# A change to a kernel

A Trainium2 kernel in raw Bass. Each change is traced through the code before it is run; then its result is given, and at the end why.

## The inputs

From the reference program:

~~~python
kernel_name = 'mk_macaron_d2_jaxref_r8_3435a4'
~~~

The reference program's inputs, by name, type and shape:

~~~text
L0_attn_x: float32 [16, 256, 128]
L0_attn_wq: float32 [128, 1024]
L0_attn_wk_down: float32 [128, 64]
L0_attn_wv_down: float32 [128, 64]
L0_attn_wk_up: float32 [32, 128]
L0_attn_wv_up: float32 [32, 128]
L0_attn_wo: float32 [1024, 128]
L0_ffn_router_w: float32 [8, 128]
L0_ffn_expert_fc: float32 [8, 128, 512]
L0_ffn_expert_proj: float32 [8, 128, 512]
L1_attn_Wq: float32 [128, 128]
L1_attn_Wk: float32 [128, 32]
L1_attn_Wv: float32 [128, 32]
L1_attn_Wo: float32 [128, 128]
L1_ffn_router_w: float32 [32, 128]
L1_ffn_router_bias: float32 [32]
L1_ffn_gate_w: float32 [32, 128, 128]
L1_ffn_up_w: float32 [32, 128, 128]
L1_ffn_down_w: float32 [32, 128, 128]
L1_ffn_sgate_w: float32 [512, 128]
L1_ffn_sup_w: float32 [512, 128]
L1_ffn_sdown_w: float32 [128, 512]
~~~

## The kernel

This version passes the check below. Parts that the changes do not touch are left out, as marked.

~~~python
import numpy as np
import concourse.bass as bass
from concourse import mybir
from contextlib import ExitStack
F32, F16, BF16, I32, U32 = (mybir.dt.float32, mybir.dt.float16, mybir.dt.bfloat16, mybir.dt.int32,
                            mybir.dt.uint32)
ALU = mybir.AluOpType
ACT = mybir.ActivationFunctionType
AX = mybir.AxisListType
P = 128
D = 128
TOKENS = 4096
NT = TOKENS // P
GT = 4
NG = NT // GT
# ... lines 16 to 23 left out
        self.tag, self.E, self.K, self.J, self.H, self.parts = tag, E, K, J, H, parts
        self.tiles = NT // parts
        self.ET = E * self.tiles
        self.HC = H // P
        blocks = TOKENS * K // P // parts + E - 1
        self.part_steps = -(-blocks // J)
        self.part_steps += -self.part_steps % 4
        self.part_blocks = self.part_steps * J
        self.steps, self.blocks = self.part_steps * parts, self.part_blocks * parts
        self.YC = 0.5
        self.slot = [g % 4 for g in range(NG)] if K == 1 else [0, 1, 0, 1, 0, 1, 2, 3]
        self.turn = [self.slot[:g].count(u) for g, u in enumerate(self.slot)]
L0 = Moe("top1", E=8, K=1, J=2, H=512, parts=2)
L1 = Moe("top4", E=32, K=4, J=4, H=128, parts=2)
AREA_WORDS = 15360
SC = 4
EARLY = 4
# ... lines 41 to 44 left out
PHASES = ["moe0", "attn0", "moe0", "moe1", "attn1", "moe1"]
class Signal:
    def __init__(self, sem):
        self.sem, self.base = sem, 0
    def at(self, n):
        return self.sem, n + self.base
def stepped(eng, first, last, body, unroll=4):
# ... lines 52 to 59 left out
def wait(eng, signal, n):
    if not is_static(n) or n > 0:
        eng.wait_ge(*signal.at(n))
def build(nc, a, out, phases=None):
    phases = phases or PHASES
    ctx = ExitStack()
    with ctx:
        def sb(name, shape, dt):
            return ctx.enter_context(nc.sbuf_tensor(name, shape, dt))
        def signal(name):
            return Signal(ctx.enter_context(nc.semaphore(name)))
        X = sb("X", [P, NT * D], F32)
# ... lines 72 to 74 left out
        FC = [sb(f"FC{i}", [P, L0.E * 512], F16) for i in range(2)]
        PJ = sb("PJ", [P, L0.E * 512], F32)
# ... lines 77 to 85 left out
        TRI = sb("TRI", [P, P], F16)
        ONES = sb("ONES", [P, P], F16)
# ... lines 88 to 104 left out
        W4 = sb("W4", [P, NT, 4], F32)
        ZERO = sb("ZERO", [P, GT * D], F32)
        AREA = sb("AREA", [P, AREA_WORDS], F32)
        area_at = [0]
        def area(shape, dt, start=None):
            if start is not None:
                area_at[0] = start
            n = int(np.prod(shape))
            words = n if dt == F32 else -(-n // 2)
            v = AREA[:, area_at[0]:area_at[0] + words]
            area_at[0] += words
            assert area_at[0] <= AREA_WORDS
            v = v if dt == F32 else v.bitcast(dt)
            if len(shape) == 2:
                v = v.rearrange("p (a b) -> p a b", b=shape[1])
            if len(shape) == 3:
# ... lines 121 to 129 stand in the diff
        *OH, MH = (route_buffer(F16) for _ in range(5))
        route_own = (LG, EX, CUM, SLOT, PICK, OH, MH)
        LG = area([L0.E * NT], F32, 0)
# ... lines 133 to 138 stand in the diff
        HA = area([1024], F32)
        HF = area([2, 1024], F32)
# ... lines 141 to 146 stand in the diff
                          HF.rearrange("p a b -> p (a b)")]}
        QS = area([3, 2048], F16, 0)
# ... lines 149 to 164 left out
        OTB0 = area([512], F16)
        KS = XNH.rearrange("p (b v k) -> p b v k", v=KV, k=256)
        WST0 = PF[:, :, :].rearrange("p a b -> p (a b)")
# ... lines 168 to 191 stand in the diff
            return PS[:, b:b + n, :].rearrange("p b c -> p (b c)")
        query_rows = nc.dram_tensor("query_rows", [2, 2, P, KV * 256], F16, kind="Internal").ap()
        for L in (L0, L1):
# ... lines 195 to 204 left out
        ln_stat, ln_step = (signal("ln_" + n) for n in ("statistics", "steps"))
        ln_norm, ln_hi = signal("ln_normed"), signal("ln_hi")
        ln_tr = signal("ln_transposed")
        ln_xt = signal("ln_xt_ready")
# ... lines 209 to 214 left out
        sh_gu, sh_silu, sh_h, sh_y, sh_add = (signal(n) for n in (
# ... lines 216 to 218 left out
        bl_tr, bl_xhi, bl_xt, bl_up, bl_act, bl_h, bl_dn, bl_y, bl_st = (signal(n) for n in (
            "block_transposed", "block_x_hi", "block_xt", "block_up", "block_act", "block_hidden", "block_down",
            "block_y", "block_stored"))
        cb_got, cb_add = ([signal(f"combine_gathered{u}") for u in range(4)],
                                    [signal(f"combine_added{u}") for u in range(4)])
        cb_step = signal("combine_steps")
        cb_tile = [signal(f"last_group_gathered{j}") for j in range(GT)]
        cb_tstep = signal("last_group_steps")
# ... lines 227 to 242 left out
            sp.dma_start(BIAS[:, :], a["bias"]).then_inc(bias_loaded.sem, 16)
# ... lines 244 to 280 left out
        def split_vector(dve, first, last):
            for n, (src, hi, lo, m) in list(enumerate(splits))[first:last]:
                dve.wait_ge(*w_hi.at(n + 1))
                nc.vector.scalar_tensor_tensor(out=lo, in0=STG[:, n % 3, :m], scalar=SW, in1=hi,
                                               op0=ALU.mult, op1=ALU.subtract).then_inc(w_lo.sem, 1)
        class Chain:
            def __init__(self, eng, sig, n=0):
                self.eng, self.sig, self.n = eng, sig, n
            def __call__(self, ins):
                self.n += 1
# ... lines 291 to 299 stand in the diff
        def ln_base(k):
            for sig, n in LN_COUNTS.items():
                sig.base = k * n
            logits.base = NG * len([ph for ph in phases[:k] if ph in ("moe0", "moe1")])
        def ln_scales(link, t0, t1):
# ... lines 305 to 327 left out
        def ln_center(dve, g):
            for j in range(GT):
                t = g * GT + j
                ins = nc.vector.tensor_scalar(XN[:, t * D:(t + 1) * D], X[:, t * D:(t + 1) * D],
                                              MEAN[:, t:t + 1], RSTD[:, t:t + 1], ALU.subtract, ALU.mult)
            ins.then_inc(ln_norm.sem, 1)
        def centered(dve, g):
            for j in range(GT):
                t = g * GT + j
                ins = nc.vector.tensor_scalar(XN[:, t * D:(t + 1) * D], X[:, t * D:(t + 1) * D],
                                              MEAN[:, t:t + 1], RSTD[:, t:t + 1], ALU.subtract, ALU.mult)
                if j < GT - 1:
                    yield
            ins.then_inc(ln_norm.sem, 1)
            yield
        def ln_transpose(pe, g, at=0, by=2):
            pe.wait_ge(*ln_norm.at(g + 1))
            wait(pe, ln_xt, g + 1 - by)
            for j in range(GT):
                t = g * GT + j
                ins = nc.tensor.transpose(banks(at + g % by)[:, j * P:(j + 1) * P], XN[:, t * D:(t + 1) * D], IDF[:, :])
            ins.then_inc(ln_tr.sem, 1)
        def ln_half(act, g, at=0, by=2):
            act.wait_ge(*ln_tr.at(g + 1))
            nc.scalar.activation(XT[:, g * 2 * GC:g * 2 * GC + GC], banks(at + g % by), ACT.Copy
                                 ).then_inc(ln_hi.sem, 1)
        def ln_rest(dve, g, at=0, by=2):
            dve.wait_ge(*ln_hi.at(g + 1))
            nc.vector.tensor_tensor(XT[:, g * 2 * GC + GC:(g + 1) * 2 * GC], banks(at + g % by),
                                    XT[:, g * 2 * GC:g * 2 * GC + GC], ALU.subtract).then_inc(ln_xt.sem, 1)
        def ln_logits(pe, L, g, bank=None):
            pe.wait_ge(*ln_xt.at(g + 1))
# ... lines 360 to 366 left out
        def ln_vector(dve, first, link, g0=0):
            if first:
                with dve.Fori(0, NG) as g:
# ... lines 370 to 376 stand in the diff
                if g > g0:
                    ln_rest(dve, g - 1)
            ln_rest(dve, NG - 1)
        def ln_scalar(act, g0=0):
            for g in range(g0, NG):
                ln_half(act, g)
        def ln_tensor(pe, L, g0=0):
            if L:
                pe.wait_ge(*w_lo.at(FIRST if L is L0 else len(splits)))
# ... lines 386 to 392 left out
        def route_tensor(pe, L, parts):
            for q in parts:
                positions(pe, L, q)
                block_row(pe, q)
# ... lines 397 to 403 stand in the diff
        def block_row(pe, q):
            pe.wait_ge(*rt_bex.at(q + 1))
            wait(pe, rt_tab, q)
            nc.tensor.transpose(banks(6)[0:1, 0:P], BEX[:, :], IDF[:, :]).then_inc(rt_brow.sem, 1)
# ... lines 408 to 417 left out
        def block_table(dve, L, q):
            dve.wait_ge(*rt_brow.at(q + 1))
# ... lines 420 to 426 stand in the diff
            lg = LG[:, :ET].rearrange("p (t e) -> p t e", e=E)
            ex = EX[:, :ET].rearrange("p (t e) -> p t e", e=E)
# ... lines 429 to 519 left out
            if L is L1:
                def per_tile(buf):
# ... lines 522 to 528 stand in the diff
                yield from link(nc.vector.tensor_tensor(w4, w4, per_tile(ZSUM), ALU.mult))
                yield from link(nc.vector.reduce_sum(zs, w4, axis=AX.X))
# ... lines 531 to 536 left out
        def route_scalar(act, L, parts):
            if L is L1:
                for q in parts:
# ... lines 540 to 546 stand in the diff
            nc.gpsimd.tensor_tensor(SPARE[0:1, :], HALFNEG[0:1, 0:1], HALFNEG[0:1, 0:1], ALU.add)
        def keep_step(pool, q, chunk, sent_ahead):
            if q == 0 and chunk in (2, 3, 11):
                pool.wait_ge(*ln_xt.at(6))
# ... lines 551 to 556 left out
        def send_rows(L, n):
            t = n // L.K
            return nc.gpsimd.indirect_dma_start(
                out=L.xs[t // L.tiles], out_offset=bass.IndirectOffsetOnAxis(ap=ROWS[L.tag][:, n:n + 1], axis=0),
                in_=XN[:, t * D:(t + 1) * D], in_offset=None).then_inc(dp_sent[t // L.tiles].sem, 16)
        def dispatch_pool(pool, L, sent_ahead):
            pool.wait_ge(*filled[L.tag].at(16 * ZERO_PIECES[L.tag]))
            for n in range(4 * AHEAD if sent_ahead else 0, NT * L.K):
# ... lines 565 to 569 left out
                send_rows(L, n)
# ... lines 571 to 578 stand in the diff
            pe.wait_ge(*w_lo.at(len(splits)))
            pe.wait_ge(*w_down.at(48))
            pe.wait_ge(*rt_step.at(route_steps(L1) // 2 + 1))
            def up(g, j):
                wait(pe, sh_h, g * SC + j - 1)
# ... lines 584 to 587 left out
            def down(g):
                wait(pe, sh_h, g * SC + SC)
                wait(pe, sh_tc, g)
                for j in range(SC):
                    ins = nc.tensor.matmul(banks(4), SD[:, j * D:(j + 1) * D], HS[:, g % 2, j * GC:(j + 1) * GC],
                                           start=j == 0, stop=j == SC - 1)
                ins.then_inc(sh_t.sem, 1)
            def turned(g):
                wait(pe, sh_tc, g + 1)
                wait(pe, sh_add, g)
                for t in range(GT):
                    ins = nc.tensor.transpose(banks(7)[:, t * D:(t + 1) * D], turned_rows[:, t * P:(t + 1) * P],
# ... lines 600 to 606 stand in the diff
                        down(g - 1)
# ... lines 608 to 624 stand in the diff
                    for g in early + late:
                        ln_transpose(pe, g, 5)
# ... lines 627 to 631 left out
        def shared_scalar(act, half, k=None):
            def columns(g):
                wait(act, sh_t, g + 1)
                wait(act, sh_y, g)
                nc.scalar.activation(turned_rows, banks(4), ACT.Copy).then_inc(sh_tc.sem, 1)
# ... lines 637 to 643 stand in the diff
                    nc.scalar.activation(HA[:, (j % 2) * GC:(j % 2 + 1) * GC], banks(j % 2), ACT.Silu,
# ... lines 645 to 656 stand in the diff
                    for g in early + late:
                        ln_half(act, g, 5)
# ... lines 659 to 662 left out
        def shared_add(dve, g):
            dve.wait_ge(*sh_y.at(g + 1))
            x = X[:, bass.ds(g * GC, GC)]
            nc.vector.scalar_tensor_tensor(out=x, in0=banks(7), scalar=L1.YC, in1=x,
                                           op0=ALU.mult, op1=ALU.add).then_inc(sh_add.sem, 1)
        def shared_group_vector(dve, g, between=None):
            for j in range(SC):
# ... lines 670 to 672 left out
                nc.vector.scalar_tensor_tensor(out=HS[:, g % 2, j * GC:(j + 1) * GC], in0=banks(2 + j % 2),
                                               scalar=1.0 / (SX * SW), in1=HA[:, (j % 2) * GC:(j % 2 + 1) * GC],
# ... lines 675 to 681 stand in the diff
            dve.wait_ge(*bias_loaded.at(16))
            dve.wait_ge(*logits.at(NG))
            steps, due = route_part(dve, L1, 1, link, banks(3)[:, :L1.ET], due=SC), [0]
            next(steps)
            def between(n):
                for _ in range(5):
# ... lines 688 to 694 stand in the diff
            assert link.n == route_steps(L1)
        def blocks_sync(sp, L):
            sp.wait_ge(*rt_step.at(route_steps(L)))
            sp.wait_ge(*dp_sent[0].at(16 * L.tiles * L.K))
# ... lines 699 to 760 left out
            def down(s, u, ex):
                for j in range(L.J):
                    for w in down_weights(ex, j):
                        pe.lower_ap(w, for_matmul_weights=False)
                pe.wait_ge(*bl_h.at(s + 1))
                if not (is_static(s) and s < 2):
                    pe.wait_ge(*bl_y.at(s - 1))
                v = u % 2
                for j in range(L.J):
                    for c, w in enumerate(down_weights(ex, j)):
                        hc = (j * L.HC + c) * P
                        ins = nc.tensor.matmul(banks(6 + v)[:, j * D:(j + 1) * D], HF[:, v, hc:hc + P], w,
                                               start=c == 0, stop=c == L.HC - 1)
                ins.then_inc(bl_dn.sem, 1)
# ... lines 775 to 828 left out
            def down(s, u):
                ex = experts(u)
                weights = [WD[:, bass.ds(ex[j], D)] for j in range(L.J)]
                for w in weights:
                    pe.lower_ap(w, for_matmul_weights=False)
                pe.wait_ge(*bl_h.at(s + 1))
                if not (is_static(s) and s < 2):
                    pe.wait_ge(*bl_y.at(s - 1))
                for j, w in enumerate(weights):
                    ins = nc.tensor.matmul(banks(6 + u % 2)[:, j * D:(j + 1) * D],
                                           activations(u)[:, j * P:(j + 1) * P], w, start=True, stop=True)
                ins.then_inc(bl_dn.sem, 1)
# ... lines 841 to 955 left out
        def blocks_vector(dve, L, last):
# ... lines 957 to 961 left out
            def step(s, u):
# ... lines 963 to 971 left out
                nc.vector.scalar_tensor_tensor(out=HF[:, v, :HCOL], in0=banks(2 + 2 * v, 2), scalar=1.0 / (SX * SW),
                                               in1=HA[:, :HCOL], op0=ALU.mult, op1=ALU.mult).then_inc(bl_h.sem, 1)
# ... lines 974 to 976 left out
            if L.parts == 2:
                for s in range(L.part_steps, L.steps):
                    step(s, s % 4)
                    n = s - L.part_steps
                    if L is L1 and n % 6 > 1 and n > 6:
                        combine_rounds(dve, L, n // 6 - 1, last, [n % 6 - 2])
                    if L is L0 and n % 2 == 1 and n > 3:
# ... lines 984 to 1001 stand in the diff
                        out=slots[L.tag][u][:, c * D:(c + 1) * D], out_offset=None, in_=L.ys[g * GT // L.tiles],
                        in_offset=bass.IndirectOffsetOnAxis(ap=ROWS[L.tag][:, g * GK + c:g * GK + c + 1], axis=0)
                    ).then_inc(got.sem, 16)
                    if L is L0 and c == 3 and g < NG // 2:
                        pool.wait_ge(*got.at(16 * (L.turn[g] * GK + c + 1)))
        def combine_rounds(dve, L, g, last, rounds):
            u, GK = L.slot[g], GT * L.K
            if 0 in rounds:
                dve.wait_ge(*cb_got[u].at((L.turn[g] + 1) * (16 * GK)))
                dve.wait_ge(*sh_add.at(g + 1))
# ... lines 1012 to 1071 left out
        def combine_vector(dve, L, k, link, nxt):
            last = not k
# ... lines 1074 to 1078 left out
            if L is L0:
                for g in range(0, NG, 2):
# ... lines 1081 to 1093 left out
                    if nxt == "moe1" and g + 2 == NG // 2:
                        dve.wait_ge(*bl_dn.at(L0.steps))
                        ahead(L0, 1)
                        route_vector(dve, L1, [0])
                        ahead(L0, -1)
# ... lines 1099 to 1104 stand in the diff
                    for n in early:
                        ln_center(dve, n)
# ... lines 1107 to 1136 left out
        def combine_tensor(pe, k, L, nxt):
            ln_base(k)
            for g in range(0, NG, 2):
# ... lines 1140 to 1146 left out
                if nxt == "moe1" and g + 2 == NG // 2:
                    pe.wait_ge(*bl_y.at(L0.steps))
# ... lines 1149 to 1151 left out
        bl_st = [bl_st, signal("block_stored1")]
        (b_w, b_cst, b_whi, b_wlo, b_pstep, b_proj, b_rope, b_v, b_pack, b_ktr, b_kt, b_q1tr, b_q1,
         b_m, b_q2tr, b_q2, b_oc, b_vt, b_on, b_otr, b_ot, b_y, b_oadd, b_nstep, b_rstep, b_s, b_max, b_st,
         b_exp, b_pv) = (signal("attn1_" + n) for n in (
             "weights", "constants", "weights_hi", "weights_lo", "pack_steps", "projected", "rotated",
             "v_copied", "packed", "k_transposed", "k_copied", "q_transposed", "q_copied", "max_written",
# ... lines 1158 to 1164 stand in the diff
             "weights", "constants", "weight_products", "weights_hi", "weights_lo", "k_products", "k_hi", "k_lo",
# ... lines 1166 to 1536 left out
        def tile_turns(eng, turn):
            for c in range(-5, NT + 3):
# ... lines 1539 to 1550 stand in the diff
            yield 18
            ln_rest(dve, 0, 7, 1)
# ... lines 1553 to 1559 stand in the diff
            yield
            yield from centered(dve, 3)
            yield 21
            ln_rest(dve, 3, 7, 1)
            yield 22
            dve.wait_ge(*bias_loaded.at(16))
# ... lines 1566 to 1572 stand in the diff
            if c == SCORED:
                pe.wait_ge(*b_on.at(c - 1))
                for g in range(NG // 2):
                    ln_logits(pe, L1, g, 7)
# ... lines 1577 to 1589 stand in the diff
                pe.wait_ge(*rt_step.at(1))
            if c == TOTALS:
# ... lines 1592 to 1598 stand in the diff
                route_exp(act, 0, g - 2)
        def attn1_sync(sp):
            for dst, name in ((WST, "aqkv"), (AOF, "awo"),
# ... lines 1602 to 1608 stand in the diff
            nc.gpsimd.memset(LNSP, LOGSP).then_inc(b_cst.sem, 1)
            nc.gpsimd.memset(V32, 0.0).then_inc(b_cst.sem, 1)
            pool.wait_ge(*b_cst.at(7))
# ... lines 1612 to 1617 stand in the diff
                wait(pool, b_ktr, t)
# ... lines 1619 to 1621 left out
                nc.gpsimd.tensor_copy(KP[:, :, :, 16:24], k8).then_inc(b_pstep.sem, 1)
                wait(pool, b_pstep, 2 * t + 1)
                nc.gpsimd.tensor_tensor(KP[:, :, :, 8:16], k8, KP[:, :, :, 0:8], ALU.subtract
                                        ).then_inc(b_pack_k.sem, 1)
            def pack_q(i, c):
# ... lines 1627 to 1632 left out
                nc.gpsimd.tensor_copy(qp[:, :, 8:16], q8).then_inc(b_pstep.sem, 1)
                wait(pool, b_pstep, 2 * t + 2)
                nc.gpsimd.tensor_tensor(qp[:, :, 16:24], q8, qp[:, :, 0:8], ALU.subtract).then_inc(b_pack.sem, 1)
            def turn(i, c):
# ... lines 1637 to 1643 stand in the diff
                    attn1_step(pool, n // 4)
                send_rows(L1, n)
        def attn1_step(pool, chunk):
            if chunk < 9:
                pool.wait_ge(*b_exp.at(min(4 * (NT - 5) + 5 * chunk // 2, 4 * NT)))
            else:
                pool.wait_ge(*b_oadd.at(NT + chunk - 10))
# ... lines 1651 to 1658 stand in the diff
                wait(pe, b_kt, (i * 4 + c // 2) * 2 + 2)
# ... lines 1660 to 1678 left out
            def values(i, c, n):
# ... lines 1680 to 1682 left out
                wait(pe, b_oc, t)
# ... lines 1684 to 1690 stand in the diff
                t = i * 8 + c
# ... lines 1692 to 1704 left out
            def q_four(c, sig):
# ... lines 1706 to 1708 left out
                ins.then_inc(sig.sem, 1)
            def turn(i, c):
                t = i * 8 + c
                for g in range(4):
# ... lines 1713 to 1718 left out
# ... lines 1719 to 1725 stand in the diff
                        wait(pe, b_q2, t + 1)
                        q_four(c + 1, b_q2tr)
                    if g == 0 and tile_exists(i, c - 3):
                        wait(pe, b_on, t - 2)
                        wait(pe, b_rope, t + 5 if tile_exists(i, c + 4) else NT)
# ... lines 1731 to 1734 left out
                    if g == 1 and tile_exists(i, c + 4):
                        wait(pe, b_pack_k, t + 5)
# ... lines 1737 to 1740 left out
                        for n in range(2):
                            ins = nc.tensor.transpose(bank1[:, n * P:(n + 1) * P],
                                                      KP[:, 2 * n:2 * n + 2, :, :].rearrange("p g r c -> p (g r c)"),
# ... lines 1744 to 1750 stand in the diff
# ... lines 1751 to 1753 left out
                    if g == 2 and tile_exists(i, c + 3):
# ... lines 1755 to 1759 left out
# ... lines 1760 to 1766 stand in the diff
            def exp(i, c, g):
                n = 4 * (i * 8 + c) + g
# ... lines 1769 to 1775 stand in the diff
                wait(act, b_pv, 4 * t + 4)
                wait(act, b_vt, t)
                nc.scalar.activation(OS, banks(6), ACT.Copy).then_inc(b_oc.sem, 1)
            def turn(i, c):
                t = i * 8 + c
# ... lines 1781 to 1787 stand in the diff
# ... lines 1788 to 1802 left out
                    if g == 3 and tile_exists(i, c + 3):
                        wait(act, b_q1tr, t + 4)
                        wait(act, b_s, 4 * t + 8)
                        nc.scalar.activation(QT1[:, (c + 3) % 2, :], bank1[:, 0:512], ACT.Copy
# ... lines 1807 to 1814 stand in the diff
                    if due[0] > c:
                        return
                    due[0] = max(due[0], next(ahead_steps, NT + 9) or 0)
            dve.wait_ge(*b_whi.at(1))
            nc.vector.scalar_tensor_tensor(out=AW[1], in0=WST, scalar=SW, in1=AW[0], op0=ALU.mult,
                                           op1=ALU.subtract).then_inc(b_wlo.sem, 1)
            dve.wait_ge(*b_cst.at(9))
# ... lines 1822 to 1842 left out
            def turn(i, c):
# ... lines 1844 to 1849 left out
                for g in range(4):
# ... lines 1851 to 1860 left out
                    if g == 1 and tile_exists(i, c - 3):
                        wait(dve, b_y, t - 2)
                        x = X[:, bass.ds((t - 3) * D, D)]
                        nc.vector.scalar_tensor_tensor(out=x, in0=banks(0)[:, 352:480], scalar=1.0 / SX, in1=x,
                                                       op0=ALU.mult, op1=ALU.add).then_inc(b_oadd.sem, 1)
                    if g == 2 and tile_exists(i, c - 2):
# ... lines 1867 to 1878 stand in the diff
        ATTN1_COUNTS.update({s: 4 * NT for s in (b_s, b_max, b_st, b_exp, b_pv)})
# ... lines 1880 to 1895 left out
        def counts(ph):
            c = {}
            if ph in ("moe0", "moe1"):
                c.update(moe_counts(L0 if ph == "moe0" else L1))
            if ph == "attn0":
                c.update(ATTN0_COUNTS)
            if ph == "attn1":
                c.update(ATTN1_COUNTS)
            return c
# ... lines 1905 to 1910 left out
        def each_phase(run):
            for s in every:
                s.base = 0
# ... lines 1914 to 1922 stand in the diff
                        ready = None
                if ph == "attn0":
                    ready = [(a_add.sem, a_add.base)]
                if ph == "attn1":
                    ready = [(b_oadd.sem, b_oadd.base)]
# ... lines 1928 to 1930 left out
        def _(sp):
            setup_sync(sp)
            def run(ph, ready, n, nxt):
# ... lines 1934 to 1937 left out
                if nxt == "attn0":
                    attn0_weights_sync(sp)
# ... lines 1940 to 1946 stand in the diff
        @block.gpsimd
        def _(pool):
            setup_pool(pool)
            def run(ph, ready, n, nxt):
# ... lines 1951 to 1957 stand in the diff
# ... lines 1958 to 1960 left out
        def _(act):
# ... lines 1962 to 2113 left out
~~~

## The check

Each version is built for the chip and then run in the instruction-level simulator with its race detector on. The run must end, and the outputs must be finite and agree with the reference within bounds. A version can fail by a data race, a semaphore race, a deadlock, NaN or inf, wrong values, a read of memory that it has not written, or a refusal by the build. The simulator fills memory that was never written with NaN and refuses most reads of bytes that still belong to an earlier tile. The race detector takes semaphore waits and drains, with what follows from them, as order. Queue order serves between TensorE's matmuls and transposes, except in the row-tile case below; on another engine it does not order a compute instruction's write after an earlier compute instruction's read, whatever the distance. It also counts as data races, when nothing orders them, two engines on one PSUM bank and 32-partition quadrant, reads included; two matmuls from different row tiles of one tiling mode into one bank and quadrant; and two Pool instructions in which different Q7 cores both read or both write the same 16 partitions, the cores being counted from each operand's start partition. A wait on an engine's compute instruction covers its earlier compute instructions. Most reads of SBUF or PSUM bytes last written under another tensor's name are refused, padding included.

## Change 1, to the kernel above

~~~diff
--- before.py
+++ after.py
@@ -121,9 +121,9 @@
                 v = v.rearrange("p (a b c) -> p a b c", b=shape[1], c=shape[2])
             return v
         route_at = [0]
-        def route_buffer(dt):
+        def route_buffer(dt, home=PJ):
             words = L1.ET if dt == F32 else L1.ET // 2
-            v = PJ[:, route_at[0]:route_at[0] + words]
+            v = home[:, route_at[0]:route_at[0] + words]
             route_at[0] += words
             return v if dt == F32 else v.bitcast(dt)
         LG, EX, CUM, SLOT, PICK = (route_buffer(F32) for _ in range(5))
@@ -133,6 +133,9 @@
         EX, CUM, SLOT, PICK = (area([L0.ET], F32) for _ in range(4))
         *OH, MH = (area([L0.ET], F16) for _ in range(5))
         ROUTE = {L0.tag: (LG, EX, CUM, SLOT, PICK, OH, MH), L1.tag: route_own}
+        beside_attn1 = [False]
+        def route_buffers(L):
+            return ROUTE_LATE if L is L1 and beside_attn1[0] else ROUTE[L.tag]
         XG = area([4, 4 * D], F32, 0)
         XTF = area([2, 4 * P], F32)
         XTB = XTF.rearrange("p a b -> p (a b)").bitcast(F16).rearrange("p (a b) -> p a b", a=2)
@@ -141,6 +144,10 @@
         HS = area([2, SC * GC], F32)
         YS = area([2, 4 * D], F32)
         YG = area([2 * GT * 4 * D], F32)
+        route_at[0] = 0
+        LG, EX, CUM, SLOT, PICK = (route_buffer(F32, YG) for _ in range(5))
+        *OH, MH = (route_buffer(F16, YG) for _ in range(5))
+        ROUTE_LATE = (LG, EX, CUM, SLOT, PICK, OH, MH)
         turned_rows = XTF[:, 0, :]
         slots = {"top1": [YG[:, u * GT * D:(u + 1) * GT * D] for u in range(4)],
                  "top4": [YG[:, :GT * 4 * D], YG[:, GT * 4 * D:], XG.rearrange("p a b -> p (a b)"),
@@ -168,24 +175,29 @@
         WQT, WOH, WKS, WVS, WUK, WUV = (WST0[:, c:c + n] for c, n in (
             (0, 1024), (1024, 1024), (2048, 192), (2240, 64), (2304, 32), (2336, 512)))
         MASKF = PB0[0][:, :, :].rearrange("p a b -> p (a b)")[:, 0:1024].bitcast(F32)
-        AW = [area([352], F16, 0), area([352], F16)]
+        QP = [area([16, 32], F16, 2048 if n == 0 else None) for n in range(4)]
+        KT = area([4, 2, 2 * P], F16)
+        assert area_at[0] <= 4096
+        V32 = area([8, 4, 32], F32, 6144)
+        KP = area([4, 2, 32], F16)
+        LNSP = area([1], F32)
+        AW = [area([352], F16), area([352], F16)]
         AOF = area([D], F32)
         COS, SIN = (area([2, 160], F32) for _ in range(2))
-        LNSP = area([1], F32)
         RT = area([2, 160], F32)
         RF = area([2, 160], F32)
-        QP = [area([16, 32], F16) for _ in range(4)]
-        KP = area([4, 2, 32], F16)
-        KT = area([4, 2, 2 * P], F16)
-        V32 = area([8, 4, 32], F32)
         QT1, QT2 = (area([2, 512], F16) for _ in range(2))
         MX = area([2, 16], F32)
-        PF1 = [area([4, 1024], F32) for _ in range(2)]
-        OS = area([4 * P], F32)
+        assert area_at[0] <= 10240
+        OS = area([4 * P], F32, 10240)
         ON = area([16, 8], F32)
         RC = area([16], F32)
         OT = area([P], F32)
-        WST = PF1[0][:, 0, 0:352]
+        assert area_at[0] <= 11264
+        WST = FC[0][:, :].bitcast(F32)[:, 0:352]
+        def exponentials(c, g):
+            home = PJ[:, g * 1024:(g + 1) * 1024]
+            return home if c % 2 else FC[g // 2][:, :].bitcast(F32)[:, g % 2 * 1024:(g % 2 + 1) * 1024]
         STG = area([3, 2048], F32, 7680)
         PS = ctx.enter_context(nc.psum_tensor("PS", [P, 8, 512], F32))
         def banks(b, n=1):
@@ -291,9 +303,9 @@
                 ins.then_inc(self.sig.sem, 1)
                 yield
                 self.eng.wait_ge(*self.sig.at(self.n))
-        def statistics(tile):
+        def statistics(tile, sig=None):
             return nc.vector.bn_stats(STAT[:, bass.ds(tile, 1), :].rearrange("p a b -> p (a b)"),
-                                      X[:, bass.ds(tile * D, D)]).then_inc(ln_stat.sem, 1)
+                                      X[:, bass.ds(tile * D, D)]).then_inc((sig or ln_stat).sem, 1)
         def ahead(L, sign):
             for sig in (rt_step, rt_choice, rt_pos, rt_bex, rt_brow, rt_tab, rt_row):
                 sig.base += sign * moe_counts(L)[sig]
@@ -370,7 +382,7 @@
                     for j in range(GT):
                         statistics(g * GT + j)
             dve.wait_ge(*consts.at(CONSTS))
-            dve.wait_ge(*ln_stat.at(NT))
+            dve.wait_ge(*(b_stat.at(0) if g0 else ln_stat.at(NT)))
             scaled(link, g0 * GT, NT)
             for g in range(g0, NG):
                 ln_center(dve, g)
@@ -397,7 +409,7 @@
         def positions(pe, L, q):
             pe.wait_ge(*rt_choice.at(q + 1))
             wait(pe, rt_row, q)
-            MH, n = ROUTE[L.tag][-1], L.ET
+            MH, n = route_buffers(L)[-1], L.ET
             nc.tensor.matmul(banks(5)[:, :n], TRI[:, :], MH[:, :n], start=True, stop=True)
             nc.tensor.matmul(banks(6)[:, :n], ONES[:, :], MH[:, :n], start=True, stop=True
                              ).then_inc(rt_pos.sem, 1)
@@ -420,7 +432,7 @@
             nc.vector.tensor_copy(BTAB[0:1, q * L.part_blocks:(q + 1) * L.part_blocks],
                                   banks(6)[0:1, 0:L.part_blocks]).then_inc(rt_tab.sem, 1)
         def route_part(dve, L, q, link, got, beside=None, due=None):
-            LG, EX, CUM, SLOT, PICK, OH, MH = ROUTE[L.tag]
+            LG, EX, CUM, SLOT, PICK, OH, MH = route_buffers(L)
             E, K, ET, TQ = L.E, L.K, L.ET, L.tiles
             T0 = q * TQ
             tq = slice(T0, T0 + TQ)
@@ -522,7 +534,7 @@
                     return buf[:, tq].unsqueeze(2).to_broadcast([P, TQ, 4])
                 w4, zs = W4[:, tq, :], ZSUM[:, tq]
                 if due:
-                    yield NG * SC
+                    yield 2 * NG * SC
                 dve.wait_ge(*rt_exp.at(2 * q + 2))
                 yield from link(nc.vector.reduce_sum(zs, ex, axis=AX.X))
                 yield from link(nc.vector.reciprocal(zs, zs))
@@ -540,7 +552,7 @@
                     for n in range(2):
                         route_exp(act, q, n)
         def route_exp(act, q, n):
-            v = W4[:, q * L1.tiles:(q + 1) * L1.tiles, :] if n else ROUTE[L1.tag][1]
+            v = W4[:, q * L1.tiles:(q + 1) * L1.tiles, :] if n else route_buffers(L1)[1]
             act.wait_ge(*rt_shift.at(2 * q + n + 1))
             nc.scalar.activation(v, v, ACT.Exp).then_inc(rt_exp.sem, 1)
         def carry_wait():
@@ -571,8 +583,12 @@
                 if L is L0 and q == 1 and n % 4 == 3:
                     pool.wait_ge(*dp_sent[q].at(16 * (n % (L.tiles * L.K) + 1)))
         def shared_groups(half, group):
-            for g in range(half * NG // 2, (half + 1) * NG // 2):
+            for g in range(NG // 2, NG) if half else range(early_groups()):
                 group(g)
+        def early_groups():
+            return NG // 2 if beside_attn1[0] else NG
+        def starts(g):
+            return g == 0 or g == early_groups()
         TAIL = [([0], []), ([1], [2]), ([3], [4]), ([5], [])]
         TAIL_END = [6, 7]
         def shared_tensor(pe, half, k=None):
@@ -600,7 +616,7 @@
                                               IDF[:, :])
                 ins.then_inc(sh_y.sem, 1)
             def group(g):
-                later = g % (NG // 2) != 0
+                later = not starts(g)
                 for j in range(SC):
                     up(g, j)
                     if j == 1 and later:
@@ -608,17 +624,21 @@
                 if later:
                     turned(g - 1)
             if half == 0:
-                for g in range(NG // 2):
+                for g in range(early_groups()):
                     group(g)
                     if g == 0:
                         positions(pe, L1, 1)
-                block_row(pe, 1)
-                down(NG // 2 - 1)
-                turned(NG // 2 - 1)
+                    if g == NG // 2 - 1:
+                        block_row(pe, 1)
+                down(early_groups() - 1)
+                turned(early_groups() - 1)
                 return
             pe.wait_ge(*bl_y.at(L1.steps))
             if k:
                 ln_base(k)
+                for g in range(NG // 2):
+                    ln_transpose(pe, g, 5)
+                return
             for i, (early, late) in enumerate(TAIL):
                 group(NG // 2 + i)
                 if k:
@@ -637,7 +657,7 @@
             def group(g):
                 for j in range(SC):
                     n = g * SC + j
-                    if j == 3 and g % (NG // 2) != 0:
+                    if j == 3 and not starts(g):
                         columns(g - 1)
                     act.wait_ge(*sh_gu.at(n + 1))
                     wait(act, sh_h, n - 1)
@@ -645,12 +665,15 @@
                                          scale=1.0 / (SX * SW)).then_inc(sh_silu.sem, 1)
             if half == 0:
                 shared_groups(0, group)
-                columns(NG // 2 - 1)
+                columns(early_groups() - 1)
                 route_scalar(act, L1, [1])
                 return
             act.wait_ge(*bl_h.at(L1.steps))
             if k:
                 ln_base(k)
+                for g in range(NG // 2):
+                    ln_half(act, g, 5)
+                return
             for i, (early, late) in enumerate(TAIL):
                 group(NG // 2 + i)
                 if k:
@@ -675,7 +698,7 @@
                                                op0=ALU.mult, op1=ALU.mult).then_inc(sh_h.sem, 1)
                 if between:
                     between(n + 1)
-            if g % (NG // 2) != 0:
+            if not starts(g):
                 shared_add(dve, g - 1)
         def shared_vector(dve):
             link = Chain(dve, rt_step, route_steps(L1) // 2)
@@ -688,7 +711,7 @@
                     if due[0] <= n:
                         due[0] = max(due[0], next(steps) or 0)
             shared_groups(0, lambda g: shared_group_vector(dve, g, between))
-            shared_add(dve, NG // 2 - 1)
+            shared_add(dve, early_groups() - 1)
             for _ in steps:
                 pass
             block_table(dve, L1, 1)
@@ -984,18 +1007,20 @@
                         combine_group(dve, L, (n - 5) // 2, last)
                 if L is L1:
                     combine_group(dve, L, NG // 2 - 1, last)
-        def combine_pool(pool, L):
+        def combine_pool(pool, L, first, last):
             GK = GT * L.K
-            for g in range(NG):
-                if g * GT % L.tiles == 0:
-                    for u in range(2):
-                        pool.wait_ge(*bl_st[u].at(8 * L.part_steps * (g * GT // L.tiles + 1)))
+            for n in range(first, last):
+                g, c = divmod(n, GK)
+                if c == 0:
+                    if g * GT % L.tiles == 0:
+                        for u in range(2):
+                            pool.wait_ge(*bl_st[u].at(8 * L.part_steps * (g * GT // L.tiles + 1)))
+                    wait(pool, cb_add[L.slot[g]], L.turn[g])
                 u = L.slot[g]
-                wait(pool, cb_add[u], L.turn[g])
-                for c in range(GK):
+                if L is L1 or L is L0:
                     if L is L1 and g < NG // 2 and c % 4 == 0 and 4 * g + c // 4 > 2:
                         pool.wait_ge(*bl_h.at(L.part_steps + 3 * (4 * g + c // 4 - 2) // 2))
-                    if L is L1 and g > max(EARLY, NG // 2) and c == 0:
+                    if L is L1 and g > NG // 2 and c == 0 and early_groups() < NG:
                         pool.wait_ge(*sh_h.at(SC * g))
                     got = cb_tile[c // L.K] if L is L1 and g == NG - 1 else cb_got[u]
                     nc.gpsimd.indirect_dma_start(
@@ -1099,6 +1124,12 @@
                 return
             if k:
                 scales(0, NT // 2)
+                for g in range(NG // 2):
+                    ln_center(dve, g)
+                    if g > 0:
+                        ln_rest(dve, g - 1, 5)
+                ln_rest(dve, NG // 2 - 1, 5)
+                return
             for i, (early, late) in enumerate(TAIL):
                 g = NG // 2 + i
                 if k:
@@ -1158,7 +1189,7 @@
              "q_max_transposed", "q_max_copied", "values_copied", "values_turned", "values_normed",
              "values_transposed", "values_t_copied", "output", "added", "norm_steps", "rotation_steps",
              "scores_by_query", "max", "scores_by_key", "exp", "values"))
-        b_pack_k = signal("attn1_k_packed")
+        b_pack_k, b_stat = signal("attn1_k_packed"), signal("attn1_statistics")
         (a_w, a_cst, a_prod, a_whi, a_wlo, a_k, a_khi, a_klo, a_v, a_vhi, a_vlo, a_q, a_qhi, a_qlo, a_s, a_max,
          a_s0, a_max0, a_mt, a_mc, a_st, a_ex, a_phi, a_plo, a_pv, a_rc, a_on, a_ohi, a_olo, a_ot, a_oc,
          a_out, a_add) = (signal("attn0_" + n) for n in (
@@ -1539,12 +1570,54 @@
                 turn(0, c)
         AHEAD = 11
         SLOT_STEPS = (4, 4, 4, 4)
-        TURNED = {17: 0, 18: 1, 19: 2, 20: 3}
+        ADDED = {4: -1, 5: 3, 6: 7, 7: 11}
+        TURNED = {4: 4, 7: 5, 11: 6, 14: 7, 17: 0, 18: 1, 19: 2, 20: 3}
+        NEXT_LAYER = 16
         SCORED, TOTALS, POSITIONS, STEPS_TO_TOTALS = 21, 23, 24, 8
-        def route_ahead(dve, ln_link):
+        def group_added(dve, g):
+            L, u, GK = L1, L1.slot[g], GT * L1.K
+            y = slots[L.tag][u]
+            dve.wait_ge(*sh_add.at(g + 1))
+            if g < NG - 1:
+                dve.wait_ge(*cb_got[u].at((L.turn[g] + 1) * (16 * GK)))
+            for k in range(L.K):
+                for j in range(GT):
+                    if g == NG - 1 and k == 0:
+                        dve.wait_ge(*cb_tile[j].at(16 * L.K))
+                    if k > 0 and j == 0:
+                        dve.wait_ge(*(cb_step.at(g * 3 + k) if g < NG - 1 else cb_tstep.at(k * GT)))
+                    t, c = g * GT + j, j * L.K + k
+                    x = X[:, t * D:(t + 1) * D]
+                    ins = nc.vector.scalar_tensor_tensor(out=x, in0=y[:, c * D:(c + 1) * D],
+                                                         scalar=W4[:, t, k:k + 1], in1=x,
+                                                         op0=ALU.mult, op1=ALU.add)
+                    if g == NG - 1 and k < L.K - 1:
+                        ins.then_inc(cb_tstep.sem, 1)
+                    if j < GT - 1:
+                        yield
+                if k == L.K - 1:
+                    ins.then_inc(cb_add[u].sem, 1)
+                elif g < NG - 1:
+                    ins.then_inc(cb_step.sem, 1)
+                yield
+            dve.wait_ge(*cb_add[u].at(L.turn[g] + 1))
+            for j in range(GT):
+                statistics(g * GT + j)
+                yield
+        def route_ahead(dve, ln_link, k):
+            for g in range(NG // 2, NG):
+                yield ADDED[g]
+                yield from group_added(dve, g)
+                dve.wait_ge(*ln_stat.at((g + 1) * GT))
+                yield from ln_scales(ln_link, g * GT, (g + 1) * GT)
+                yield from centered(dve, g)
+                yield [c for c in TURNED if TURNED[c] == g][0] + 1
+                ln_rest(dve, g, 7, 1)
+                yield
+            ln_base(k)
             rt_link = Chain(dve, rt_step)
             yield 15
-            dve.wait_ge(*ln_stat.at(12))
+            dve.wait_ge(*b_stat.at(12))
             yield from ln_scales(ln_link, 0, 12)
             for g in range(3):
                 yield from centered(dve, g)
@@ -1553,7 +1626,7 @@
             yield 19
             ln_rest(dve, 1, 7, 1)
             yield
-            dve.wait_ge(*ln_stat.at(16))
+            dve.wait_ge(*b_stat.at(16))
             yield from ln_scales(ln_link, 12, 16)
             yield 20
             ln_rest(dve, 2, 7, 1)
@@ -1566,7 +1639,8 @@
             dve.wait_ge(*logits.at(NG // 2))
             yield from route_part(dve, L1, 0, rt_link, banks(7), (TOTALS + 1, POSITIONS + 1))
             assert rt_link.n == route_steps(L1) // 2
-        def route_ahead_tensor(pe, c):
+        def route_ahead_tensor(pe, c, k):
+            ln_base(k if c >= NEXT_LAYER else k - 1)
             if c in TURNED:
                 pe.wait_ge(*b_on.at(c - 1))
                 ln_transpose(pe, TURNED[c], 7, 1)
@@ -1577,13 +1651,14 @@
             if c == TOTALS:
                 pe.wait_ge(*b_on.at(c - 1))
                 pe.wait_ge(*rt_choice.at(1))
-                nc.tensor.matmul(banks(7), ONES[:, :], ROUTE[L1.tag][-1], start=True, stop=True
+                nc.tensor.matmul(banks(7), ONES[:, :], route_buffers(L1)[-1], start=True, stop=True
                                  ).then_inc(rt_tot.sem, 1)
             if c == POSITIONS:
                 pe.wait_ge(*b_on.at(c - 1))
-                nc.tensor.matmul(banks(7), TRI[:, :], ROUTE[L1.tag][-1], start=True, stop=True
+                nc.tensor.matmul(banks(7), TRI[:, :], route_buffers(L1)[-1], start=True, stop=True
                                  ).then_inc(rt_pos.sem, 1)
-        def route_ahead_read(pe, c):
+        def route_ahead_read(pe, c, k):
+            ln_base(k if c >= NEXT_LAYER else k - 1)
             if c in TURNED:
                 pe.wait_ge(*ln_xt.at(TURNED[c] + 1))
             if c == SCORED:
@@ -1592,7 +1667,8 @@
                 pe.wait_ge(*rt_step.at(STEPS_TO_TOTALS))
             if c == POSITIONS:
                 pe.wait_ge(*rt_read.at(1))
-        def route_ahead_scalar(act, c, g):
+        def route_ahead_scalar(act, c, g, k):
+            ln_base(k if c > NEXT_LAYER else k - 1)
             if c - 1 in TURNED and g == 0:
                 ln_half(act, TURNED[c - 1], 7, 1)
             if c == TOTALS + 1 and g > 1:
@@ -1602,7 +1678,9 @@
                               (COS[:, :, :], "acos"), (SIN[:, :, :], "asin")):
                 sp.dma_start(dst, a[name]).then_inc(b_w.sem, 16)
         def attn1_pool(pool):
-            pool.wait_ge(*ln_norm.at(NG))
+            pool.wait_ge(*ln_norm.at(NG // 2))
+            for u in range(2):
+                pool.wait_ge(*bl_st[u].at(8 * L1.steps))
             for q in QP:
                 nc.gpsimd.memset(q[:, :, :], 0.0).then_inc(b_cst.sem, 1)
             nc.gpsimd.memset(KP[:, :, :, :], 0.0).then_inc(b_cst.sem, 1)
@@ -1612,6 +1690,12 @@
             nc.gpsimd.memset(KP[:, :, :, 24], MSCALE).then_inc(b_cst.sem, 1)
             nc.gpsimd.memset(V32[:, :, :, 8], 1.0).then_inc(b_cst.sem, 1)
             pool.wait_ge(*b_cst.at(9))
+            gathered = [NT * L1.K // 2]
+            def gathers(n):
+                upto = min(gathered[0] + n, NT * L1.K)
+                combine_pool(pool, L1, gathered[0], upto)
+                gathered[0] = upto
+            gathers(8)
             def pack_k(i, c):
                 t = i * 8 + c
                 wait(pool, b_rope, t + 1)
@@ -1637,7 +1721,9 @@
                 if tile_exists(i, c + 4):
                     pack_k(i, c + 4)
                     pack_q(i, c + 4)
+                    gathers(4)
             tile_turns(pool, turn)
+            assert gathered[0] == NT * L1.K
             pool.wait_ge(*rt_row.at(1))
             for n in range(4 * AHEAD):
                 if n % 4 == 0:
@@ -1651,8 +1737,7 @@
         def attn1_tensor(pe, k):
             pe.wait_ge(*b_wlo.at(1))
             pe.wait_ge(*b_cst.at(9))
-            pe.wait_ge(*ln_xt.at(NG))
-            ln_base(k)
+            pe.wait_ge(*ln_xt.at(NG // 2))
             def scores(i, c, g):
                 t = i * 8 + c
                 wait(pe, b_q1, t + 1)
@@ -1684,7 +1769,7 @@
                 for g in range(4):
                     at = odd * 512 + k * 256
                     ins = nc.tensor.matmul(banks(6)[32 * g:32 * (g + 1), odd * 256:(odd + 1) * 256],
-                                           V32[:, (c // 2 * 2 + k) % 8, g, :], PF1[c % 2][:, g, at:at + 256],
+                                           V32[:, (c // 2 * 2 + k) % 8, g, :], exponentials(c, g)[:, at:at + 256],
                                            start=k == 0, stop=k == 1)
                 ins.then_inc(b_pv.sem, 1)
             def values_turned(i, c):
@@ -1719,7 +1804,7 @@
                     if g == 3 and tile_exists(i, c - 1):
                         values(i, c - 1, 3)
                     if g == 3:
-                        route_ahead_tensor(pe, c)
+                        route_ahead_tensor(pe, c, k)
                     if g == 0 and tile_exists(i, c + 1):
                         wait(pe, b_m, t + 2)
                         wait(pe, b_q1, t + 3 if tile_exists(i, c + 2) else NT)
@@ -1744,7 +1829,7 @@
                                                       IDH[:, :])
                         ins.then_inc(b_ktr.sem, 1)
                     if g == 1 and tile_exists(i, c - 2):
-                        route_ahead_read(pe, c - 1)
+                        route_ahead_read(pe, c - 1, k)
                         values_turned(i, c - 2)
                     if g == 1 and tile_exists(i, c - 3):
                         wait(pe, b_ot, t - 2)
@@ -1760,7 +1845,8 @@
                         q_four(c + 3, b_q1tr)
             tile_turns(pe, turn)
         def attn1_scalar(act, k):
-            ln_base(k)
+            for u in range(2):
+                act.wait_ge(*bl_st[u].at(8 * L1.steps))
             act.wait_ge(*b_w.at(64))
             nc.scalar.activation(AW[0], WST, ACT.Copy, scale=SW).then_inc(b_whi.sem, 1)
             act.wait_ge(*b_cst.at(9))
@@ -1769,7 +1855,7 @@
                 wait(act, b_st, n + 1)
                 if tile_exists(i, c - 2):
                     wait(act, b_pv, 4 * (i * 8 + c) - 4)
-                nc.scalar.activation(PF1[c % 2][:, g, :], banks(4, 2), ACT.Exp, bias=LNSP[:, 0:1],
+                nc.scalar.activation(exponentials(c, g), banks(4, 2), ACT.Exp, bias=LNSP[:, 0:1],
                                      scale=SCALE1).then_inc(b_exp.sem, 1)
             def values_copy(i, c):
                 t = i * 8 + c
@@ -1781,7 +1867,7 @@
                 for g in range(4):
                     if tile_exists(i, c):
                         exp(i, c, g)
-                    route_ahead_scalar(act, c, g)
+                    route_ahead_scalar(act, c, g, k)
                     if g == 0 and tile_exists(i, c - 2):
                         values_copy(i, c - 2)
                     if g == 0 and tile_exists(i, c - 3):
@@ -1807,8 +1893,7 @@
                                              ).then_inc(b_q1.sem, 1)
             tile_turns(act, turn)
         def attn1_vector(dve, last, k, ln_link):
-            ln_base(k)
-            ahead_steps, due = route_ahead(dve, ln_link), [NT]
+            ahead_steps, due = route_ahead(dve, ln_link, k), [NT]
             due[0] = next(ahead_steps)
             def between(c, n):
                 for _ in range(n):
@@ -1867,12 +1952,12 @@
                         norm(i, c - 2)
                     if g == 3 and not last and tile_exists(i, c - 3):
                         wait(dve, b_oadd, t - 2)
-                        statistics(t - 3)
+                        statistics(t - 3, b_stat)
                     if g == 3 and tile_exists(i, c + 5):
                         rope(i, c + 5)
             tile_turns(dve, turn)
             assert next(ahead_steps, NT) == NT
-        ATTN1_COUNTS = {b_w: 64, b_cst: 9, b_whi: 1, b_wlo: 1, b_pack_k: NT, b_pstep: 2 * NT}
+        ATTN1_COUNTS = {b_w: 64, b_cst: 9, b_whi: 1, b_wlo: 1, b_pack_k: NT, b_pstep: 2 * NT, b_stat: NT}
         ATTN1_COUNTS.update({s: NT for s in (b_proj, b_rope, b_v, b_pack, b_ktr, b_kt, b_q1tr, b_q1, b_m,
                                              b_q2tr, b_q2, b_on, b_otr, b_ot, b_y, b_oadd, b_nstep, b_rstep)})
         ATTN1_COUNTS.update({s: NT for s in (b_oc, b_vt)})
@@ -1914,9 +1999,16 @@
             ready = [(x_loaded.sem, 16)]
             for n, ph in enumerate(phases):
                 ln_base(n)
+                beside_attn1[0] = "attn1" in phases[:n + 1]
                 run(ph, ready, n, phases[n + 1] if n + 1 < len(phases) else None)
+                nxt = phases[n + 1] if n + 1 < len(phases) else None
+                held = (*cb_got, *cb_add, *cb_tile, cb_step, cb_tstep, sh_add, *bl_st)
                 for s, c in counts(ph).items():
-                    s.base += c
+                    if nxt != "attn1" or s not in held:
+                        s.base += c
+                if ph == "attn1":
+                    for s, c in counts("moe1").items():
+                        s.base += c if s in held else 0
                 if ph in ("moe0", "moe1"):
                     ready = [(cb_add[u].sem, cb_add[u].base) for u in range(4)]
                     if n + 1 < len(phases):
@@ -1940,7 +2032,7 @@
                 if ph == "attn0":
                     attn0_sync(sp)
                 if ph == "attn1":
-                    sp.wait_ge(*ln_norm.at(NG))
+                    sp.wait_ge(*ln_norm.at(NG // 2))
                     attn1_sync(sp)
             each_phase(run)
             sp.wait_ge(*written.at(16 * NG))
@@ -1951,7 +2043,7 @@
                 if ph in ("moe0", "moe1"):
                     L = L0 if ph == "moe0" else L1
                     dispatch_pool(pool, L, first_group(n))
-                    combine_pool(pool, L)
+                    combine_pool(pool, L, 0, NT * L.K // 2 if nxt == "attn1" else NT * L.K)
                 if ph == "attn0":
                     attn0_pool(pool)
                 if ph == "attn1":
~~~

### Trace

1. Hunks in order.
- `route_buffer` takes a home; `ROUTE_LATE` is a second L1 routing set, cut from `YG`. `route_buffers(L)` picks it while `beside_attn1[0]` holds.
- The attention area is re-laid (QP, KT, V32, KP, AW, OS, ON and others). `PF1` becomes `exponentials`, in `FC` and `PJ`; `WST` moves to `FC[0]`.
- `statistics` takes a signal; `b_stat` is new and replaces `ln_stat` for the sums made of attn1's own output (`statistics(t - 3, b_stat)`).
- `early_groups()` and `starts(g)` replace fixed halves in the shared expert (tensor, scalar, vector). The half 1 paths return early when `k` is set.
- `combine_pool(pool, L, first, last)` runs over gather numbers; its `sh_h` wait gets a new condition.
- For L1, `combine_vector` with `k` normalises groups 0 to 3 only.
- `group_added` and `route_ahead` do moe1's groups 4 to 7 within attn1; `TURNED` grows and `ln_base` is switched by `NEXT_LAYER`.
- `attn1_pool` issues gathers; pool, act and sp get new start waits.
- `each_phase` sets `beside_attn1[0]` and holds back the bases of some signals until attn1 ends.

2. Does the area layout overlap live data? From the allocation order: XG 0..2048, XTF to 3072, HA to 4096, HF to 6144, HS (2x2048) to 10240, YS to 11264, YG to 15360. The four L1 slots are the halves of YG, XG and HF.
- New: QP 4x256 words gives 2048..3072, KT 1024 words gives 4096.
- From 6144: V32 1024 to 7168, KP 128 to 7296, LNSP 7297, two AW of 176 to 7649, AOF 7777, COS and SIN 8417, RT and RF 9057, QT1 and QT2 10081, MX 10113, which is under 10240.
- OS from 10240 to 10752, then ON 10880, RC 10896, OT 11024, under 11264.

Only XTF, HA, HS and YS are reused, and no slot is touched. All the asserts hold.

3. Does `ROUTE_LATE` fit? L1.ET is 32 x 16 = 512: five F32 buffers take 2560 words and five F16 take 1280, so 3840 of YG's 4096. In attn1 it lies over slots 0 and 1, used by groups 4 and 5. Those are added from steps `ADDED = {4: -1, 5: 3,...}`, in the same DVE generator ahead of `route_part`, which writes the buffers. A clash there is closed by the generator's sequence together with the `cb_got` and `cb_add` waits in `group_added`.

4. Are old readers of the reused bytes done? Pool and ACT wait `bl_st[u].at(8 * L1.steps)`, which covers the stores out of YS and, through the block chain, earlier PE work on HS and XTF. The bases of `bl_st` are held across the phase boundary (`held` contains `*bl_st`), so the number means moe1's own stores. SP waits `ln_norm.at(NG // 2)`, issued by DVE after its blocks. The start waits hold. Who last reads `FC` lies in left-out lines; its size follows L0, whose last phase is index 2.

5. `WST` in `FC[0]` against the first exponentials at c = 0, which also write `FC[0]`: PE starts after `pe.wait_ge(*b_wlo.at(1))`, and `exp` waits `b_st`, which PE makes later. The reads of `WST` are therefore over.

6. LN bases: phase 4 starts under `ln_base(4)`, and the tail of moe1 uses its `k`, the same layer. PE and ACT use `k - 1` for early steps and `k` from `NEXT_LAYER` (ACT from the step after it); the vector generator switches with `ln_base(k)` after group 7. `b_stat.at(0)` in `ln_vector` is met after the base rises by NT, so it means all NT sums.

7. Now the gathers, trip by trip. `phases` is moe0, attn0, moe0, moe1, attn1, moe1.
- moe1, n = 3: `"attn1" in phases[:4]` is False, so `early_groups()` is 8. `shared_groups(0, ...)` runs all eight groups, incrementing `sh_h` once per (g, j): 8 x SC = 32. `combine_pool(pool, L, 0, 64)` gathers groups 0 to 3.
- attn1, n = 4: `"attn1" in phases[:5]` is True, so `beside_attn1[0]` is True and `early_groups()` returns `NG // 2` = 4.

In attn1_pool `gathered` starts at 128 // 2 = 64. `gathers(8)` runs n = 64..71: g = 4, c = 0..7. The condition `g > NG // 2` is 4 > 4, False. Then `gathers(4)` per turn: turn c = -4 does 72..75 and c = -3 does 76..79. At c = -2, n = 80: g = 5, c = 0.

8. At n = 80: `if L is L1 and g > NG // 2 and c == 0 and early_groups() < NG:` reads True, 5 > 4, 0 == 0, 4 < 8. Pool therefore executes `pool.wait_ge(*sh_h.at(SC * g))`, `sh_h.at(20)`. Which base does it carry?
- `at` returns `n + self.base`. In `each_phase`, after moe1 with `nxt == "attn1"`, every s in `counts(ph)` gets `s.base += c` unless it is in `held = (*cb_got, *cb_add, *cb_tile, cb_step, cb_tstep, sh_add, *bl_st)`. `sh_h` is not there, although `sh_add` is.
- The body of `moe_counts` is left out. But the second moe1 waits on `sh_h` from small numbers again (`wait(act, sh_h, n - 1)`), and `sh_add`, its sibling, is counted there through `counts("moe1")`; those waits need the base to rise by 32.

So the base is 32 and the wait asks for `sh_h` >= 52.

9. Can anything raise `sh_h` to 52 in attn1? Its printed increment is in `shared_group_vector`, called in the moe1 phases only. All 32 of the first moe1 are spent; number 33 comes from the vector engine in the second moe1, after attn1_vector ends. That engine needs Pool in attn1: pack_k and pack_q for tiles c + 4 >= 3 come after the stuck wait, and `group_added(5)` waits `cb_got` for gathers never issued. PE waits `b_pack_k` for tile 3. Pool waits on the vector engine's next phase, which waits on Pool. The loop is closed.

10. Is the same condition harmless elsewhere? In the last moe1 it is True, and groups 4 to 7 do run in half 1 there under the current base, so it is met. In the first moe1, g stays below 4. Only attn1 misuses it.

11. Other places: `cb_tile` and `cb_tstep` bases are held, so group 7's waits in attn1 count from the right number. `cb_add` for group 4 waits `L.turn[4]` = 2, made by groups 0 and 2 in moe1. No earlier race shows in the printed lines.

12. Weighing: the Pool wait at gather 80 is met on every schedule, very early in attn1, and depends only on `sh_h` being counted per phase, which the repeated small waits require. The forecast is a hang: Pool stands at `sh_h` 52 with 32 reached, and PE, ACT and the vector engine stop behind it.

Verdict before the run: it deadlocks (chance of passing: 6 in 100).

### Result

The version deadlocked.

~~~text
DeadlockException: Deadlock detected!
simulate(): machine quiescent with 9 timeline(s) still parked — deadlock:
  Core 0: DVE waits for PE, PE waits for PL, PL waits for DVE.
  The program has branches, so an instruction said to be still to come may never run.
  Core 0: DVE is stuck at I-9331 (TensorReduce, kernel.py:1938): attn1_scores_by_query (Sem194) is 6 and must be >= 7. PE I-30321 (Matmult, kernel.py:1749) would add 1, but comes 7 instructions after I-30312, where PE is stuck; 121 more instructions would add to it.
  Core 0: PE is stuck at I-30312 (EventSemaphore, just before kernel.py:1827): attn1_k_packed (Sem199) is 3 and must be >= 4. PL I-1995 (TensorTensor, kernel.py:1708) would add 1, but comes 12 instructions after I-1978, where PL is stuck; 28 more instructions would add to it.
  Core 0: PL is stuck at I-1978 (RegisterMove, just before kernel.py:1026): shared_hidden (Sem136) is 32 and must be >= 52. DVE I-10806 (TensorScalarPtr, kernel.py:696) would add 1, but comes 879 instructions after I-9331, where DVE is stuck; 31 more instructions would add to it.
  Core 0: SP is stuck at I-589 (EventSemaphore, just before kernel.py:729): route_steps (Sem121) is 186 and must be >= 268. DVE I-10355 (TensorScalarPtr, kernel.py:445) would add 1, but comes 609 instructions after I-9331, where DV
~~~

## Trying a fix

Step 8 found it: Pool's stop, `shared_hidden` 32 against 52, is base 32 plus `SC * g` = 20. The wait should remain in the last moe1, whose `combine_pool` call starts at 0, and vanish from attn1's calls, which start at 64 or above.

~~~diff
--- before.py
+++ after.py
@@ -1021,5 +1021,5 @@
                     if L is L1 and g < NG // 2 and c % 4 == 0 and 4 * g + c // 4 > 2:
                         pool.wait_ge(*bl_h.at(L.part_steps + 3 * (4 * g + c // 4 - 2) // 2))
-                    if L is L1 and g > NG // 2 and c == 0 and early_groups() < NG:
+                    if L is L1 and g > NG // 2 and c == 0 and first == 0:
                         pool.wait_ge(*sh_h.at(SC * g))
                     got = cb_tile[c // L.K] if L is L1 and g == NG - 1 else cb_got[u]
~~~

Attn1 no longer asks for increments of the next phase; its gathers keep the `bl_st` and `cb_add` waits with held bases. The 56 gathers after the first 8 take 14 turns, ahead of their additions. The last moe1 keeps its wait. The risk is a second fault that the hang hid, in the new area layout, `ROUTE_LATE` or the late layer-norm groups, none of which ran to the end. Chance of passing: 70 in 100.

The patched version passed the check.

The run confirms that attn1 and the last moe1 now end with right values and no race found; the patched version was not run on a chip. The patch cures the fault: attn1's gathers drop a wait that belongs to another phase, and the wait in the last moe1 stays. It gives up no part of the change. No other printed wait of Pool shows the same slip.

## Why change 1 failed

A wait is never met when an increment that it still needs can only come, through the engines' own program orders and waits, after the wait itself. Before the change, `combine_pool` ran all its gathers inside its own moe1, under that phase's base. A chip would hang too; the Trainium skill's page on debugging hangs lists unsatisfiable semaphore waits as a cause.

The trace in hindsight. The forecast before the run was right. Step 8 decided it, and step 9 closed the cycle; its `sh_h` "number 33" is the first of the 32 increments that the message still expects, the vector engine's one instruction plus "31 more". The three packed tiles of steps 7 and 9 recount correctly.

The base in step 8 was inferred, since `moe_counts` is left out; the message settles it. Step 4 rested on an unprinted block chain and left the last reader of `FC` open; the patched version, whose only difference from the failing one is the wait's condition, shows that the check finds no race there.

To carry over. When part of a phase's work moves into the next phase, evaluate each flag and semaphore base in its waits at the phase where they now execute, and ask whether the awaited increment can come while the waiter stands still.
